# A change to a kernel

A Trainium2 kernel in raw Bass for eight cores. Each change is traced through the code before it is run; then its result is given, and at the end why.

## The inputs

From the reference program:

~~~python
kernel_name = 'mk_seq_preln_d2_jaxref_1024_8afe0c'
~~~

The reference program's inputs, by name, type and shape, before any split over the cores:

~~~text
L0_attn_x: float32 [8, 2048, 1024]
L0_attn_W_DQ: float32 [512, 64]
L0_attn_W_UQ: float32 [64, 512]
L0_attn_W_DKV: float32 [1024, 64]
L0_attn_W_UKV: float32 [128, 1024]
L0_attn_W_QR: float32 [64, 64]
L0_attn_W_KR: float32 [64, 64]
L0_attn_W_O: float32 [64, 64]
L0_attn_q_norm_w: float32 [64]
L0_attn_k_norm_w: float32 [64]
L0_ffn_weight: float32 [1024, 1024]
L1_attn_W_dq: float32 [256, 1024]
L1_attn_W_uq: float32 [1024, 256]
L1_attn_W_dkv: float32 [256, 1024]
L1_attn_W_uk: float32 [1024, 256]
L1_attn_W_uv: float32 [1024, 256]
L1_attn_W_o: float32 [1024, 1024]
L1_ffn_W1: float32 [1024, 4096]
L1_ffn_b1: float32 [4096]
L1_ffn_quantum_phases: float32 [4096]
L1_ffn_quantum_weights_real: float32 [4096]
L1_ffn_quantum_weights_imag: float32 [4096]
L1_ffn_W2: float32 [4096, 1024]
L1_ffn_b2: float32 [1024]
~~~

## The kernel

This version passes the check below. Parts that the changes do not touch are left out, as marked.

~~~python
import itertools
import math
import numpy as np
import concourse.bass as bass
import concourse.mybir as mybir
from concourse.bass_utils import run_bass_kernel_spmd
F32 = mybir.dt.float32
BF16 = mybir.dt.bfloat16
AF = mybir.ActivationFunctionType
OP = mybir.AluOpType
AX = mybir.AxisListType
T = 2048
D = 1024
NCH = 8
NQ = 4
QW = 512
# ... lines 17 to 29 left out
LO, HI = slice(0, 64), slice(64, 128)
# ... lines 31 to 34 left out
    def up(self, *step):
        self.n += 1
        assert (self.name, *step) not in self.counted
        self.counted[(self.name, *step)] = self.n
        return self.sem, 1
# ... lines 40 to 43 left out
    def at(self, *step):
        return self.sem, self.known[(self.name, *step)] if self.known else 1
def pair_steps():
    out = []
    for c in range(NCH):
        for qq in range(NQ):
# ... lines 50 to 52 left out
STEP = pair_steps()
NSTEP = len(STEP)
FIRST = {s[5]: n for n, s in enumerate(STEP) if s[2] == 0}
LAST = {s[5]: n for n, s in enumerate(STEP) if s[2] == 4 * s[1] + 3}
E_TURN = list(itertools.accumulate((1 if s[2] else 0 for s in STEP), initial=0))
E_USER = {E_TURN[n]: n for n, s in enumerate(STEP) if s[2]}
# ... lines 59 to 66 stand in the diff
        return None
    return (w - 2 + (t - 4) // 3, (t - 4) % 3) if qq == 2 else (w - 2 if qq == 1 else w - 1, t - 4)
class Kernel:
    def __init__(self, known):
        self.nc = bass.Bass("TRN2", target_bir_lowering=False, dynamic_dma_scratch_size=1024)
        self.counted = {}
        self.known = known
        self.declare_dram()
        self.allocate()
    def sig(self, name):
        return Sig(self.nc, name, self.counted, self.known)
    def declare_dram(self):
        self.dr = {}
        for name, shape, dt in (
# ... lines 81 to 87 left out
            self.dr[name] = self.nc.dram_tensor(name, shape, dt, kind="ExternalInput").ap()
        self.y_out = self.nc.dram_tensor("y_out", [T, D], F32, kind="ExternalOutput").ap()
# ... lines 90 to 93 left out
    def allocate(self):
        K = 1024
        self.XA = self.sb("XA", [128, NCH, T])
        self.X = [self.XA[:, c, :] for c in range(NCH)]
# ... lines 98 to 102 left out
        self.ALL1 = self.sb("ALL1", [128, 128])
        self.SM = self.sb("SM", [128, 64])
# ... lines 105 to 113 left out
        self.PSA = self.nc.alloc_psum_tensor("PS", [128, 8 * QW], F32)
        self.PS = [self.PSA[:, QW * i:QW * (i + 1)] for i in range(8)]
# ... lines 116 to 127 left out
        self.EQT, self.EKT, self.WOE2, self.BO, self.G2 = (
            self.ov(nm, [128, 128], F32, 90 * K + 512 * i) for i, nm in enumerate(("EQT", "EKT", "WOE2", "BO", "G2")))
# ... lines 130 to 141 left out
        self.SQ0, self.LNT0, self.RS0 = (
            (first[:], self.SCR[:, 1024 * i:1024 * (i + 1)]) for i, first in enumerate((self.SQ, self.LNT, self.RS)))
# ... lines 144 to 171 left out
        self.QK, self.VP = (qk0, qk1), (vp0, vp1)
        self.ZA, self.REC, self.TMP, self.LNZ = (za0, za1), (rec0, rec1), (tmp0, tmp1), (lnz0, self.TMPE)
# ... lines 174 to 203 left out
    def pe_entry(self, e):
# ... lines 205 to 208 left out
        self.pe_l0a_ov(e)
        self.pe_spread0(e, 0)
        self.pe_x(e, 2)
        self.pe_spread0(e, 1)
# ... lines 213 to 224 stand in the diff
    def pe_x(self, e, g):
        for c in range(NCH):
            n = 8 * g + c
            if n >= 4:
# ... lines 229 to 236 left out
    def pe_spread0(self, e, g):
        e.wait_ge(*self.pool.at("ones"))
        e.wait_ge(*self.dve.at("dge", g))
        if g:
            e.wait_ge(*self.act.at("rb", 0, g - 1))
        for k in range(2):
            mm = e.matmul(self.PS[4 + k][:], self.ALL1[:], self.DGE[g % 2][:, QW * k:QW * (k + 1)], start=True, stop=True)
        mm.then_inc(*self.pe.up("stats", g))
    def act_entry(self, e):
        e.wait_ge(*self.pool.at("ones"))
        e.activation(self.SM[:, 6:7], self.SM[:, 5:6], AF.Ln)
        self.act_x(e, 0)
        self.act_x(e, 1)
        self.act_stats(e, 0)
        self.act_x(e, 2)
        self.act_stats(e, 1)
        self.act_unit(e, 0, 0, 0)
# ... lines 254 to 264 stand in the diff
            n = 8 * g + c
            if n % 4 != 3:
                e.wait_ge(*self.pe.at("xT", n))
                e.activation(self.X[c][:, QW * g:QW * (g + 1)], self.PS[n % 4][:], AF.Copy).then_inc(*self.act.up("x", n))
# ... lines 269 to 271 left out
        e.activation(rs, self.MV[:, 8 * g + 1:8 * (g + 1):2], AF.Ln, bias=self.SM[:, 5:6]).then_inc(*self.act.up("rsd_ln", g))
        e.wait_ge(*self.act.at("rsd_ln", g))
        e.activation(rs, rs, AF.Exp, scale=-0.5).then_inc(*self.act.up("rsd", g))
    def act_stats(self, e, g):
        cols = slice(QW * g, QW * (g + 1))
        e.wait_ge(*self.pe.at("stats", g))
        e.activation(self.MU[:, cols], self.PS[4][:], AF.Copy)
        e.activation(self.RBC[:, cols], self.PS[5][:], AF.Copy).then_inc(*self.act.up("rb", 0, g))
    def dve_entry(self, e):
        for g in range(NQ):
# ... lines 282 to 292 left out
            for n in (8 * g + 3, 8 * g + 7):
                e.wait_ge(*self.pe.at("xT", n))
                e.tensor_copy(self.X[n % 8][:, QW * g:QW * (g + 1)], self.PS[3][:]).then_inc(*self.dve.up("x", n))
            if g == 1:
                self.dve_l0a_ov(e)
# ... lines 298 to 305 stand in the diff
        e.wait_ge(*self.dve.at("mv", g))
        e.wait_ge(*self.act.at("rsd", g))
        for i in range(4):
            tt = 4 * g + i
# ... lines 310 to 320 stand in the diff
        L, cols = ln // 2, slice(QW * qq, QW * (qq + 1))
        m, q = self.ln_banks(ln, qq)
        e.wait_ge(*self.pool.at("squares", L, 28 + qq))
        if qq >= 2:
# ... lines 325 to 329 left out
        for qq in which:
            self.act_ln_mean(e, ln, qq)
        for qq in which:
            self.act_ln_rstd(e, ln, qq)
    def pe_ln(self, e, qq):
        cols = slice(QW * qq, QW * (qq + 1))
# ... lines 336 to 341 left out
        for c in range(NCH):
            e.wait_ge(*self.pool.at("ff0", qq, c))
            e.matmul(self.PS[m][:], self.MEAN1[:], self.X[c][:, cols], start=(c == 0), stop=(c == 7))
# ... lines 345 to 349 left out
    def act_ln_squares(self, e, qq):
        for c in range(NCH):
            if c >= 2:
                e.wait_ge(*self.pe.at("ln_q", qq, c - 2))
            elif qq:
                e.wait_ge(*(self.pe.at("ln", 2, qq - 1) if c else self.pe.at("ln_q", qq - 1, 6)))
            e.wait_ge(*self.pool.at("ff0", qq, c))
            e.activation((self.RBF, self.TMPE)[c % 2], self.X[c][:, QW * qq:QW * (qq + 1)], AF.Square).then_inc(*self.act.up("ln_sq", qq, c))
    def act_ln_mean(self, e, ln, qq):
        cols = slice(QW * qq, QW * (qq + 1))
        m = self.ln_banks(ln, qq)[0]
        e.wait_ge(*self.pe.at("ln", ln, qq))
        e.activation(self.MU[:, cols], self.PS[m][:], AF.Copy).then_inc(*self.act.up("mu", ln, qq))
        e.activation(self.SA[:, cols], self.PS[m][:], AF.Square).then_inc(*self.act.up("ln_mu2", ln, qq))
    def act_ln_rstd(self, e, ln, qq):
        cols = slice(QW * qq, QW * (qq + 1))
        e.wait_ge(*self.dve.at("ln_var", ln, qq))
        e.activation(self.SA[:, cols], self.SA[:, cols], AF.Ln).then_inc(*self.act.up("ln_ln", ln, qq))
# ... lines 368 to 371 left out
    def dve_lnv(self, e, ln, qq):
        cols = slice(QW * qq, QW * (qq + 1))
        e.wait_ge(*self.act.at("ln_mu2", ln, qq))
        e.scalar_tensor_tensor(self.SA[:, cols], self.PS[self.ln_banks(ln, qq)[1]][:], LN_EPS, self.SA[:, cols],
                               OP.add, OP.subtract).then_inc(*self.dve.up("ln_var", ln, qq))
# ... lines 377 to 399 stand in the diff
        if u:
# ... lines 401 to 412 stand in the diff
                    e.wait_ge(*s)
    def pe_unit(self, e, L, c, u):
        self.pe_banks_free(e, L, c, u)
        if L:
            self.pe_unit1(e, c, u)
        else:
            self.pe_unit0(e, c, u)
    def pe_bsum(self, e, L, c):
# ... lines 421 to 426 stand in the diff
        if L:
            for u in range(N_UNIT[L]):
                self.pe_unit(e, L, 0, u)
        self.pe_bsum(e, L, 0)
        for n in range(0, NSTEP + 6, 2):
            for i in (n, n + 1):
                if i < NSTEP:
                    self.pe_scores(e, L, i)
            for i in (n - 2, n - 1):
                if 0 <= i < NSTEP:
                    self.pe_values(e, L, i)
            if n == NSTEP + 2:
# ... lines 439 to 442 left out
            if 4 <= n < NSTEP + 4 and n - 3 == LAST[STEP[n - 3][5]]:
                self.pe_zsum(e, L, STEP[n - 3][5])
            c, g = n // 40 + 1, n % 40 // 2
            if c < NCH:
                if UNIT_AT[L][g] is not None:
                    self.pe_unit(e, L, c, UNIT_AT[L][g])
                if g == BOUND_AT[L]:
                    self.pe_bsum(e, L, c)
        for qq in range(2, NQ):
            self.pe_lnf(e, 2 * L + 1, qq)
    def e_tile(self, L, n):
        return self.EB[E_TURN[n] % 4] if STEP[n][2] else self.ZA[L][STEP[n][5] % 2]
    def pe_scores(self, e, L, n):
        c, qq, t, kc, q0, w = STEP[n]
        qk, s = self.QK[L][c % 2], n % 2
        if n >= 2:
            e.wait_ge(*self.act.at("exp", L, n - 2))
        if n % 40 == 0:
            if L:
                e.wait_ge(*self.act.at("copy", 1, c, 3))
# ... lines 463 to 509 stand in the diff
                    self.act_square(e, L, sums_at(n)[0])
            if n == NSTEP + 2:
# ... lines 512 to 523 stand in the diff
        c, cols = w // 4, slice(QW * (w % 4), QW * (w % 4 + 1))
        e.wait_ge(*self.pool.at("xadd", L, w))
        if w > 4:
            e.wait_ge(*self.pool.at("squares", L, w - 1))
        e.activation(self.PT[:] if c else self.SQA[:, cols], self.X[c][:, cols], AF.Square).then_inc(*self.act.up("square", L, w))
    def act_exp(self, e, L, n):
        c, qq, t, kc, q0, w = STEP[n]
        if n % 40 == 0:
            e.wait_ge(*self.dve.at("negc", L, c))
        if t == 0 and w >= 2:
            e.wait_ge(*self.pe.at("Z", L, w - 2))
        if t and E_TURN[n] >= 4:
            prev = E_USER[E_TURN[n] - 4]
            e.wait_ge(*self.pe.at("PV", L, prev))
            e.wait_ge(*self.dve.at("zadd", L, prev))
        e.wait_ge(*self.pe.at("S", L, n))
# ... lines 540 to 549 stand in the diff
        e.activation(self.REC[L][:], self.LNZ[L][:], AF.Exp, scale=-1.0).then_inc(*self.act.up("rz", L, w))
    def pool_attn(self, e, L):
        if L == 0:
            for v in range(NQ):
                self.pool_nc(e, 0, v)
                if v:
                    self.pool_qmul(e, 0, v - 1)
            self.pool_qmul(e, 0, 3)
            for v in range(NQ):
                self.pool_nc(e, 1, v)
        for n in range(NSTEP):
            c, qq, t, kc, q0, w = STEP[n]
            if t < 4:
                tri = self.e_tile(L, n)[:, :, q0:q0 + 128]
                e.wait_ge(*self.act.at("exp", L, n))
                e.affine_select(tri, tri, [[0, 2], [1, 128]], OP.is_ge, 0.0, base=0, channel_multiplier=-1).then_inc(*self.pool.up("sel", L, n))
            if t == 3 and w:
                self.pool_xadd(e, L, w - 1)
            if sums_at(n):
                self.pool_sums(e, L, *sums_at(n))
# ... lines 570 to 577 stand in the diff
        for k in range(3):
            self.pool_sums(e, L, 31, k)
    def pool_sums(self, e, L, w, k):
        c, cols = w // 4, slice(QW * (w % 4), QW * (w % 4 + 1))
        x, s, q = self.X[c][:, cols], self.SA[:, cols], self.SQA[:, cols]
        if k == 0 and c:
# ... lines 584 to 586 left out
            e.tensor_tensor(s, s if c > 1 else self.X[0][:, cols], x, OP.add).then_inc(*self.pool.up("sum", L, w))
        if k == 2 and c:
# ... lines 589 to 591 left out
            e.tensor_tensor(q, q, self.PT[:], OP.add).then_inc(*self.pool.up("squares", L, w))
    def pool_xadd(self, e, L, w):
        x = self.X[w // 4][:, QW * (w % 4):QW * (w % 4 + 1)]
        e.wait_ge(*self.dve.at("ctx", L, w))
        e.tensor_tensor(x, x, self.TMP[L][w % 2][:], OP.add).then_inc(*self.pool.up("xadd", L, w))
    def dve_attn(self, e, L):
        if L:
            for p in range(8):
# ... lines 600 to 613 stand in the diff
                    self.dve_unit1(e, c, g)
                else:
                    self.dve_unit0(e, c, g)
                if g == BOUND_AT[L] - 1:
                    self.dve_bsq(e, L, c)
                if g == BOUND_AT[L]:
                    self.dve_negc(e, L, c)
# ... lines 621 to 633 stand in the diff
            self.dve_bmax(e, 1, c, 2 * u)
            self.dve_bmax(e, 1, c, 2 * u + 1)
    def dve_zadd(self, e, L, n):
        c, qq, t, kc, q0, w = STEP[n]
        if t == 0:
            return
        z = self.ZA[L][w % 2][:, :, q0:QW]
        e.wait_ge(*(self.pool.at("sel", L, n) if t < 4 else self.act.at("exp", L, n)))
        if t == 1:
            e.wait_ge(*self.pe.at("PV", L, n - 1))
# ... lines 644 to 654 stand in the diff
        else:
            e.wait_ge(*(self.dve.at("kadd", c, p - 4) if p >= 4 else self.pool.at("qmul", c, p)))
        col = 32 + 8 * (c % 2) + p
        e.tensor_reduce(self.SM[:, col:col + 1], self.QK[L][c % 2][:, p // 4, QW * (p % 4):QW * (p % 4 + 1)], AX.X, OP.max,
                        apply_absolute_value=True).then_inc(*self.dve.up("bmax", L, c, p))
    def dve_bsq(self, e, L, c):
        i = c % 2
        e.wait_ge(*self.dve.at("bmax", L, c, 7))
        e.tensor_reduce(self.SM[:, 48 + 2 * i:50 + 2 * i], self.SM[:, 32 + 8 * i:40 + 8 * i].rearrange("p (a b) -> p a b", a=2), AX.X, OP.max).then_inc(*self.dve.up("bmax2", L, c))
        e.wait_ge(*self.dve.at("bmax2", L, c))
        e.tensor_tensor(self.SM[:, 52 + 2 * i:54 + 2 * i], self.SM[:, 48 + 2 * i:50 + 2 * i], self.SM[:, 48 + 2 * i:50 + 2 * i], OP.mult).then_inc(*self.dve.up("bsq", L, c))
    def dve_negc(self, e, L, c):
        i = c % 2
        e.wait_ge(*self.pe.at("bsum", L, c))
        e.tensor_reduce(self.SM[:, 58 + i:59 + i], self.PS[6][0:128, 0:2], AX.X, OP.add).then_inc(*self.dve.up("bsum2", L, c))
        e.wait_ge(*self.dve.at("bsum2", L, c))
        if c >= 2:
            e.wait_ge(*self.act.at("exp", L, 40 * (c - 1) - 1))
        e.tensor_scalar(self.SM[:, 56 + i:57 + i], self.SM[:, 58 + i:59 + i], -0.5, -43.0, OP.mult, OP.max).then_inc(*self.dve.up("negc", L, c))
    def sp_l0a(self, e):
        e.wait_ge(*self.dve.at("diag"))
        for i, tn in enumerate((self.EQT, self.EKT, self.WOE2, self.G2)):
            e.dma_start(out=tn[64:128, 64:128], in_=self.STG[:, 64 * i:64 * (i + 1)]).then_inc(*self.diag_ld.up16("all"))
    def pool_ones(self, e):
# ... lines 679 to 681 left out
        e.memset(self.SM[:, 5:6], LN_EPS).then_inc(*self.pool.up("ones"))
# ... lines 683 to 687 left out
        e.memset(self.BO[64:128, 64:128], 1.0).then_inc(*self.pool.up("blocks"))
# ... lines 689 to 691 left out
        for ch in range(4):
            e.matmul(self.PS[6][0:64, 0:64], self.W_DQ[:, 64 * ch:64 * (ch + 1)], self.W_UQ[:, 64 * ch:64 * (ch + 1)], start=(ch == 0), stop=(ch == 3))
        for ch in range(8):
            e.matmul(self.PS[6][0:64, 64:128], self.W_DKV[:, 64 * ch:64 * (ch + 1)], self.W_UKV[:, 128 * ch:128 * ch + 64], start=(ch == 0), stop=(ch == 7))
        for ch in range(8):
            mm = e.matmul(self.PS[6][0:64, 128:192], self.W_UKV[:, 128 * ch + 64:128 * (ch + 1)], self.W_DKV[:, 64 * ch:64 * (ch + 1)], start=(ch == 0), stop=(ch == 7))
        mm = e.matmul(self.PS[6][0:64, 192:256], self.W_KR, self.W_QR, start=True, stop=True)
# ... lines 699 to 707 left out
    def dve_l0a_ov(self, e):
# ... lines 709 to 713 left out
        for i, tn in enumerate((self.EQT, self.EKT, self.WOE2, self.G2)):
# ... lines 715 to 717 left out
        e.tensor_single_scalar(self.SM[:, 3:4], self.QNW, HD ** -0.5, OP.mult).then_inc(*self.dve.up("sm3"))
        e.wait_ge(*self.dve.at("sm3"))
        e.tensor_tensor(self.SM[:, 2:3], self.SM[:, 3:4], self.KNW, OP.mult).then_inc(*self.dve.up("w0a"))
    def pool_nc(self, e, c, v):
        cols = slice(QW * v, QW * (v + 1))
# ... lines 723 to 727 left out
        if c >= 2:
            e.wait_ge(*self.pe.at("unit", c - 2, 11))
        e.tensor_tensor(nc, self.X[c][:, cols], self.MU[:, cols], OP.subtract).then_inc(*self.pool.up("nc_sub", c, v))
# ... lines 731 to 775 stand in the diff
            before = n - 1 if c else v - 2
            if before >= 0:
                e.wait_ge(*self.pool.at("qmul", before // 4, before % 4))
# ... lines 779 to 800 stand in the diff
            e.dma_start(out=self.WPA[:, 256 * ch:256 * (ch + 1)], in_=self.dr["wuq1"][128 * ch:128 * (ch + 1), :]).then_inc(*self.wpa_ld.up16("uq"))
        for ch in range(4):
            e.dma_start(out=self.W0[ch][:], in_=self.dr["w0T"][128 * ch:128 * (ch + 1), :]).then_inc(*self.w0_ld[ch].up16(ch))
        e.wait_ge(*self.pe.at("PV", 0, 279))
        for ch in range(8):
            e.dma_start(out=self.WPB[:, 256 * ch:256 * (ch + 1)], in_=self.dr["wuk1"][128 * ch:128 * (ch + 1), :]).then_inc(*self.wpb_ld.up16("uk"))
        e.wait_ge(*self.pool.at("xadd", 0, 31))
        for ch in range(4, 8):
# ... lines 809 to 811 left out
        for ch in range(2):
            e.dma_start(out=self.WPA[:, 1024 * ch:1024 * (ch + 1)], in_=self.dr["wdq1"][128 * ch:128 * (ch + 1), :]).then_inc(*self.wpa_ld.up16("dq"))
        for ch in range(8):
# ... lines 815 to 822 left out
        for k, (nm, nch) in enumerate((("b1", 32), ("b2", 8), ("qwr", 32), ("th1", 32), ("qwi", 32))):
# ... lines 824 to 830 left out
    def pe_latent_a(self, e):
# ... lines 832 to 835 left out
        e.wait_ge(*self.dve.at("bsum2", 0, 7))
# ... lines 837 to 841 left out
    def act_latent_a(self, e):
        e.wait_ge(*self.pe.at("at", 1))
        for m in range(2):
            e.activation(self.AT[m][:], self.PS[6][:, 256 * m:256 * (m + 1)], AF.Copy).then_inc(*self.act.up("at", m))
    def pe_l0f(self, e):
        e.wait_ge(*self.dve.at("wabs", 7))
        e.matmul(self.PS[7][0:128, 0:8], self.ALL1[:], self.SM[:, 20:28], start=True, stop=True).then_inc(*self.pe.up("wsum"))
# ... lines 849 to 876 left out
        for qq in range(NQ):
# ... lines 878 to 894 left out
    def pe_spread(self, e, qq):
# ... lines 896 to 898 left out
        e.matmul(self.PS[6][:], self.ALL1[:], self.DG[0][:], start=True, stop=True).then_inc(*self.pe.up("rab", qq))
# ... lines 900 to 902 left out
        e.matmul(self.PS[7][:], self.ALL1[:], self.DG[1][:], start=True, stop=True).then_inc(*self.pe.up("asb", qq))
    def pe_ff0(self, e, qq, ms):
        for m in ms:
# ... lines 906 to 911 left out
            for kc in range(8):
                if m == 0:
                    e.wait_ge(*self.dve.at("aq", qq, kc))
                    if qq == 0:
                        e.wait_ge(*self.dve.at("wq", kc))
# ... lines 917 to 919 left out
    def act_l0f(self, e):
        for m in range(2):
            e.wait_ge(*self.pe.at("kef", m))
            for nn in range(2):
                e.activation(self.KEF[m][:, 512 * nn:512 * (nn + 1)], self.PS[2 + nn][:], AF.Copy).then_inc(*self.act.up("kef", m, nn))
        self.act_abs(e, 0)
        for nn in range(2):
            e.wait_ge(*self.pe.at("vef", nn, 1))
            for m in range(2):
                e.activation(self.VEF[m][:, 512 * nn:512 * (nn + 1)], self.PS[2 + m][:], AF.Copy).then_inc(*self.act.up("vef", nn, m))
            if nn == 0:
                self.act_asb(e, 0)
        for qq in (1, 2):
# ... lines 933 to 939 left out
        for qq in (1, 2, 3):
# ... lines 941 to 953 left out
    def act_asb(self, e, qq):
# ... lines 955 to 957 left out
        e.activation(self.ASB[qq % 2][:], self.PS[7][:], AF.Copy).then_inc(*self.act.up("asb", qq))
    def pool_l0f(self, e):
        for qq in range(NQ):
# ... lines 961 to 966 left out
    def pool_centre(self, e, qq, c):
        cols = slice(QW * qq, QW * (qq + 1))
# ... lines 969 to 974 left out
        e.tensor_tensor(self.DC[qq % 2][c], self.X[c][:, cols], self.MU[:, cols], OP.subtract).then_inc(*self.pool.up("dc", qq, c))
    def pool_ff0(self, e, qq):
        for m in range(NCH):
            x = self.X[m][:, QW * qq:QW * (qq + 1)]
            e.wait_ge(*self.dve.at("ff0", qq, m))
            e.tensor_tensor(x, x, self.SC[2 + m % 2][:], OP.add).then_inc(*self.pool.up("ff0", qq, m))
    def dve_l0f(self, e):
        for ch in range(8):
            e.wait_ge(*self.w0_ld[ch].at(ch))
            e.tensor_reduce(self.SM[:, 20 + ch:21 + ch], self.W0[ch][:], AX.X, OP.add, apply_absolute_value=True).then_inc(*self.dve.up("wabs", ch))
        e.wait_ge(*self.pe.at("wsum"))
        e.tensor_reduce(self.SM[:, 28:29], self.PS[7][0:128, 0:8], AX.X, OP.add).then_inc(*self.dve.up("wmean"))
        e.wait_ge(*self.dve.at("wmean"))
        e.tensor_scalar(self.SM[:, 29:30], self.SM[:, 28:29], 1.0 / (1024.0 * 1024.0), 1e-8, OP.mult, OP.add).then_inc(*self.dve.up("wscale"))
# ... lines 989 to 991 left out
        e.tensor_single_scalar(self.SM[:, 19:20], self.SM[:, 29:30], -1.0 / 127.0, OP.mult).then_inc(*self.dve.up("wthr"))
        e.wait_ge(*self.dve.at("wthr"))
        for ch in range(8):
# ... lines 995 to 997 left out
            e.tensor_scalar(up[:], self.W0[ch][:], self.SM[:, 30:31], None, OP.is_gt).then_inc(*self.dve.up("wup", ch))
            e.wait_ge(*self.dve.at("wup", ch))
            e.scalar_tensor_tensor(self.WQ[:, 1024 * ch:1024 * (ch + 1)], self.W0[ch][:], self.SM[:, 31:32], up[:], OP.is_lt, OP.subtract).then_inc(*self.dve.up("wq", ch))
        self.dve_amax(e, 0)
        self.dve_scales(e, 0)
        for qq in range(NQ):
# ... lines 1004 to 1008 left out
            for m in range(NCH):
# ... lines 1010 to 1018 left out
                e.tensor_tensor(self.SC[2 + m % 2][:], self.PS[m % 3][:], self.ASB[qq % 2][:], OP.mult).then_inc(*self.dve.up("ff0", qq, m))
    def dve_amax(self, e, qq):
        cols = slice(QW * qq, QW * (qq + 1))
# ... lines 1022 to 1032 left out
        e.tensor_tensor(am[:], am[:], self.RBC[:, cols], OP.mult).then_inc(*self.dve.up("amr", qq))
    def dve_scales(self, e, qq):
# ... lines 1035 to 1038 left out
        e.tensor_reduce(self.SM[:, a], self.PS[4][:].rearrange("p (i t) -> p i t", i=4), AX.X, OP.max).then_inc(*self.dve.up("am", qq))
        e.wait_ge(*self.dve.at("am", qq))
        e.tensor_single_scalar(self.SM[:, a], self.SM[:, a], 1e-8, OP.add).then_inc(*self.dve.up("ascale", qq))
        e.wait_ge(*self.dve.at("ascale", qq))
        e.reciprocal(self.SM[:, r], self.SM[:, a])
        e.tensor_scalar_mul(self.SM[:, s], self.SM[:, a], self.SM[:, 19:20]).then_inc(*self.dve.up("ainv", qq))
        e.wait_ge(*self.dve.at("ainv", qq))
        e.tensor_single_scalar(self.SM[:, r], self.SM[:, r], 127.0, OP.mult).then_inc(*self.dve.up("a127", qq))
# ... lines 1047 to 1053 left out
    def dve_quant(self, e, qq):
        cols = slice(QW * qq, QW * (qq + 1))
# ... lines 1056 to 1058 left out
        e.tensor_tensor(self.FBC[:], self.PS[6][:], self.RBC[:, cols], OP.mult).then_inc(*self.dve.up("fb", qq))
        e.wait_ge(*self.dve.at("fb", qq))
        for c in range(NCH):
            d = self.DC[qq % 2][c]
            e.tensor_tensor(d, d, self.FBC[:], OP.mult).then_inc(*self.dve.up("z", qq, c))
# ... lines 1064 to 1069 left out
            e.tensor_scalar(self.AQW[qq % 2][:, QW * c:QW * (c + 1)], d, MAGIC, MAGIC, OP.add, OP.subtract).then_inc(*self.dve.up("aq", qq, c))
    def sp_l1a(self, e):
        e.wait_ge(*self.dve.at("aq", 3, 7))
        for ch in range(8):
            e.dma_start(out=self.WA[0][:, 256 * ch:256 * (ch + 1)], in_=self.dr["wdq1T"][128 * ch:128 * (ch + 1), :]).then_inc(*self.w1a_ld.up16("down"))
        e.wait_ge(*self.pe.at("ff0", 3, 7))
        for ch in range(8):
            e.dma_start(out=self.WA[1][:, 256 * ch:256 * (ch + 1)], in_=self.dr["wdkv1T"][128 * ch:128 * (ch + 1), :]).then_inc(*self.w1a_ld.up16("down"))
        e.wait_ge(*self.dve.at("ff0", 3, 7))
        for ch in range(2):
            e.dma_start(out=self.WUQT[:, 1024 * ch:1024 * (ch + 1)], in_=self.dr["wuq1T"][128 * ch:128 * (ch + 1), :]).then_inc(*self.w1b_ld.up16("up"))
    def act_l1a(self, e):
        e.wait_ge(*self.w1b_ld.at("up"))
        e.activation(self.WUQT[:], self.WUQT[:], AF.Copy, scale=0.125).then_inc(*self.act.up("wuqt"))
    def pe_l1a_down(self, e):
        e.wait_ge(*self.w1a_ld.at("down"))
        for qq in range(NQ):
# ... lines 1087 to 1098 left out
        for qq in range(NQ):
# ... lines 1100 to 1108 left out
    def dve_xn1(self, e, qq, c):
        cols = slice(QW * qq, QW * (qq + 1))
# ... lines 1111 to 1116 left out
        e.tensor_tensor(t[:], self.X[c][:, cols], self.MU[:, cols], OP.subtract).then_inc(*self.dve.up("xs1", qq, c))
        e.wait_ge(*self.dve.at("xs1", qq, c))
        e.tensor_tensor(t[:], t[:], self.RBC[:, cols], OP.mult).then_inc(*self.dve.up("xn1", qq, c))
    def pe_unit1(self, e, c, u):
# ... lines 1121 to 1123 left out
        for i in range(2):
# ... lines 1125 to 1133 left out
            else:
                for j in range(4):
                    kc = 4 * v + j
# ... lines 1137 to 1140 left out
    def act_unit1(self, e, c, u):
        cols = slice(1024 * (u % 2), 1024 * (u % 2 + 1))
        dst = self.VP[1][c % 2][:, cols] if u >= 4 else self.QK[1][c % 2][:, u // 2, cols]
        e.wait_ge(*self.pe.at("unit1", c, u))
        e.activation(dst, self.PSA[:, 6 * QW:8 * QW], AF.Copy).then_inc(*self.act.up("copy", 1, c, u))
# ... lines 1146 to 1151 left out
    def dve_l1f_angles(self, e):
# ... lines 1153 to 1158 left out
        e.scalar_tensor_tensor(A[:, 64:96], V[:, 64:96], 0.1, V[:, 0:32], OP.mult, OP.add).then_inc(*self.dve.up("angles"))
        e.wait_ge(*self.dve.at("angles"))
        e.tensor_single_scalar(N, A, INV2PI, OP.mult).then_inc(*self.dve.up("angles_t"))
        e.wait_ge(*self.dve.at("angles_t"))
        e.tensor_scalar(N, N, MAGIC, MAGIC, OP.add, OP.subtract).then_inc(*self.dve.up("angles_n"))
        e.wait_ge(*self.dve.at("angles_n"))
        e.scalar_tensor_tensor(A, N, -TPI_HI, A, OP.mult, OP.add).then_inc(*self.dve.up("angles_hi"))
        e.wait_ge(*self.dve.at("angles_hi"))
        e.scalar_tensor_tensor(A, N, -TPI_LO, A, OP.mult, OP.add).then_inc(*self.dve.up("angles_lo"))
        e.wait_ge(*self.dve.at("angles_lo"))
        e.tensor_single_scalar(V[:, 0:32], A[:, 64:96], INV2PI, OP.mult).then_inc(*self.dve.up("offsets"))
# ... lines 1170 to 1172 left out
    def dve_l1f_phases(self, e):
# ... lines 1174 to 1176 left out
        e.tensor_tensor(S[:, 32:64], S[:, 224:256], V[:, 104:136], OP.mult).then_inc(*self.dve.up("ph_a"))
        e.wait_ge(*self.dve.at("ph_a"))
        e.tensor_tensor(S[:, 0:32], S[:, 0:32], S[:, 32:64], OP.add).then_inc(*self.dve.up("ph_b"))
        e.wait_ge(*self.dve.at("ph_b"))
        e.scalar_tensor_tensor(V[:, 32:64], S[:, 0:32], 0.1, V[:, 32:64], OP.mult, OP.mult).then_inc(*self.dve.up("phases"))
    def sp_l1f(self, e):
        e.wait_ge(*self.pe.at("PV", 1, 279))
# ... lines 1184 to 1199 left out
    def act_wh(self, e, g):
        if g < 64 * NQ:
# ... lines 1202 to 1204 left out
            e.activation(self.WH[g % 3][:], self.WF[g % 3][:], AF.Copy).then_inc(*self.act.up("wh", g))
# ... lines 1206 to 1209 left out
    def act_turns(self, e, qq, fc):
# ... lines 1211 to 1214 left out
        e.activation(self.TB[n % 4][:], self.PS[fc % 4][:], AF.Identity, bias=self.VEC[:, fc:fc + 1],
                     scale=0.1 * INV2PI).then_inc(*self.act.up("turns", n))
# ... lines 1217 to 1219 left out
    def act_ach(self, e, n):
        qq, fc = n // NFC, n % NFC
# ... lines 1222 to 1224 left out
        e.activation(self.ACH[:, QW * fc:QW * (fc + 1)], self.TB[n % 4][:], AF.Copy).then_inc(*self.act.up("ach", n))
    def act_xnh(self, e, qq, c):
# ... lines 1227 to 1229 left out
        e.activation(self.XNH[:, QW * c:QW * (c + 1)], self.XT[c % 2][:], AF.Copy).then_inc(*self.act.up("xnh", qq, c))
# ... lines 1231 to 1317 left out
        cols = slice(QW * qq, QW * (qq + 1))
# ... lines 1319 to 1333 left out
        for qq in range(NQ):
# ... lines 1335 to 1342 left out
        for qq in range(NQ):
# ... lines 1344 to 1362 left out
        for kc in range(8):
# ... lines 1364 to 1467 left out
def _host_inputs(inputs, core):
    f32 = np.float32
    x = np.ascontiguousarray(np.asarray(inputs["L0_attn_x"])[core]).astype(
        f32, copy=False)
# ... lines 1472 to 1517 left out
~~~

## The check

Each version is built for the chip and then run in the instruction-level simulator with its race detector on. The run must end, and the outputs must be finite and agree with the reference within bounds. A version can fail by a data race, a semaphore race, a deadlock, NaN or inf, wrong values, a read of memory that it has not written, or a refusal by the build. The simulator fills memory that was never written with NaN and refuses most reads of bytes that still belong to an earlier tile.

## Change 1, to the kernel above

~~~diff
--- before.py
+++ after.py
@@ -59,8 +59,12 @@
 UNIT_AT = ((None, None, 0, None, 1, 2, 3, None, 4, 5, 6, 7, 8, None, 9, 10, 11, None, None, None),
            (None, None, 0, None, 1, None, 2, None, 3, None, None, None, 4, None, None, None, 5, None, None, None))
 N_UNIT = (12, 6)
+KIND0 = (("raw", 0), ("ss", 0), ("raw", 1), ("ss", 1), ("g", 0), ("v", 0),
+         ("raw", 2), ("ss", 2), ("raw", 3), ("ss", 3), ("g", 1), ("v", 1))
+FIRST_PAIR_AFTER = {1: 0, 4: 1, 3: 2, 6: 4, 5: 3, 7: 6, 8: 5, 10: 7, 9: 8, 11: 9}
 BOUND_AT = (18, 14)
 Z_AT = [(LAST[w] + 3) // 2 for w in range(32)]
+WINDOW_ENDED = {LAST[w]: w for w in range(32)}
 def sums_at(n):
     c, qq, t, kc, q0, w = STEP[n]
     if w < 2 or not 4 <= t < (10 if qq == 2 else 7):
@@ -213,12 +217,12 @@
         self.pe_unit(e, 0, 0, 0)
         self.pe_x(e, 3)
         self.pe_unit(e, 0, 0, 1)
+        self.pe_unit(e, 0, 0, 2)
+        self.pe_spread0(e, 2)
+        self.pe_unit(e, 0, 0, 4)
         self.pe_unit(e, 0, 0, 3)
-        self.pe_spread0(e, 2)
-        self.pe_unit(e, 0, 0, 2)
-        self.pe_unit(e, 0, 0, 4)
         self.pe_spread0(e, 3)
-        for u in (6, 5, 7, 9, 8, 10, 11):
+        for u in (6, 5, 7, 8, 10, 9, 11):
             self.pe_unit(e, 0, 0, u)
     def x_turned(self, n):
         return self.dve if n % 4 == 3 else self.act
@@ -254,11 +258,10 @@
         self.act_x(e, 3)
         self.act_unit(e, 0, 0, 1)
         self.act_stats(e, 2)
+        self.act_unit(e, 0, 0, 2)
         self.act_unit(e, 0, 0, 3)
-        self.act_unit(e, 0, 0, 2)
-        self.act_unit(e, 0, 0, 4)
         self.act_stats(e, 3)
-        for u in (6, 5, 7, 9, 8, 10, 11):
+        for u in (6, 5, 7, 8, 9, 11):
             self.act_unit(e, 0, 0, u)
     def act_x(self, e, g):
         for c in range(NCH):
@@ -298,8 +301,12 @@
             if g == 0:
                 e.wait_ge(*self.ident_ld.at("i"))
             self.dve_diag(e, g)
-        for v in range(NQ):
-            self.dve_unit0_first(e, v)
+        for h in range(2):
+            for v in (2 * h, 2 * h + 1):
+                self.dve_kmul(e, 0, v)
+            for v in (2 * h, 2 * h + 1):
+                self.dve_kadd(e, 0, v)
+            self.dve_bmax0(e, 0, h)
     def dve_diag(self, e, g):
         if g >= 2:
             e.wait_ge(*self.pe.at("stats", g - 2))
@@ -310,11 +317,6 @@
             e.tensor_scalar_mul(self.DGE[g % 2][:, 128 * i:128 * (i + 1)], self.I128[:], self.MV[:, 2 * tt:2 * tt + 1])
             mm = e.tensor_scalar_mul(self.DGE[g % 2][:, QW + 128 * i:QW + 128 * (i + 1)], self.I128[:], self.RSD[:, tt:tt + 1])
         mm.then_inc(*self.dve.up("dge", g))
-    def dve_unit0_first(self, e, v):
-        self.dve_kmul(e, 0, v)
-        self.dve_kadd(e, 0, v)
-        self.dve_bmax(e, 0, 0, v)
-        self.dve_bmax(e, 0, 0, 4 + v)
     def ln_banks(self, ln, qq):
         return (3, 5) if ln == 2 else (2 * (qq % 2), 2 * (qq % 2) + 1)
     def pe_lnf(self, e, ln, qq):
@@ -377,23 +379,21 @@
     def units_done(self, L, c, u):
         if L:
             return [self.act.at("copy", 1, c, u)]
-        if u % 3 == 0:
-            return [self.act.at("sq", c, u // 3)]
-        if u % 3 == 1:
-            return [self.act.at("lnr", c, u // 3)]
-        return [self.act.at("v", c, u // 3), self.dve.at("kadd", c, u // 3)]
-    def banks0(self, c, v):
-        return 2 if c == 0 and v % 2 else 6
+        kind, v = KIND0[u]
+        if kind == "g":
+            return [self.dve.at("kadd", c, 2 * v + 1)]
+        return [self.act.at({"raw": "sq", "ss": "lnr", "v": "v"}[kind], c, v)]
+    def banks0(self, c, u):
+        return 2 if c == 0 and u in (2, 3, 5, 8, 9, 11) else 6
+    def z_read(self, L, g):
+        w = max((w for w in range(32) if Z_AT[w] <= g), default=None)
+        return [] if w is None else [self.dve.at("zs", L, w)]
     def pe_banks_free(self, e, L, c, u):
         if L == 0 and c == 0:
-            v = u // 3
-            if u % 3:
-                for s in self.units_done(0, 0, u - 1):
+            if u in FIRST_PAIR_AFTER:
+                for s in self.units_done(0, 0, FIRST_PAIR_AFTER[u]):
                     e.wait_ge(*s)
-            elif v >= 2:
-                for s in self.units_done(0, 0, u - 4):
-                    e.wait_ge(*s)
-            elif v == 1:
+            elif u == 2:
                 e.wait_ge(*self.act.at("x", 30))
                 e.wait_ge(*self.dve.at("x", 31))
             return
@@ -401,12 +401,10 @@
             for s in self.units_done(L, c, u - 1):
                 e.wait_ge(*s)
         if c:
-            g = 20 * (c - 1) + UNIT_AT[L].index(u)
+            for s in self.z_read(L, 20 * (c - 1) + UNIT_AT[L].index(u)):
+                e.wait_ge(*s)
             if UNIT_AT[L].index(u) > BOUND_AT[L]:
                 e.wait_ge(*self.dve.at("bsum2", L, c))
-            for w in range(32):
-                if Z_AT[w] < g and (w == 31 or Z_AT[w + 1] >= g):
-                    e.wait_ge(*self.act.at("lnz", L, w))
             if u == 0:
                 e.wait_ge(*self.dve.at("bsum2", L, c - 1))
                 for s in self.units_done(L, c - 1, N_UNIT[L] - 1):
@@ -421,6 +419,8 @@
         e.wait_ge(*self.dve.at("bsq", L, c))
         last = N_UNIT[L] - 1 if c == 0 or not L else 4
         for s in self.units_done(L, c, last):
+            e.wait_ge(*s)
+        for s in self.z_read(L, 20 * (c - 1) + BOUND_AT[L]):
             e.wait_ge(*s)
         e.matmul(self.PS[6][0:128, 0:2], self.ALL1[:], self.SM[:, 52 + 2 * (c % 2):54 + 2 * (c % 2)], start=True, stop=True).then_inc(*self.pe.up("bsum", L, c))
     def pe_attn(self, e, L):
@@ -463,47 +463,46 @@
             else:
                 e.wait_ge(*self.dve.at("kadd", c, 3))
                 e.wait_ge(*self.pool.at("qmul", c, 3))
-                e.wait_ge(*self.act.at("v", c, 3))
-        for half, rows in enumerate((LO, HI)):
-            mm = e.matmul(self.PSA[:, 1024 * s + 512 * half + q0:1024 * s + 512 * (half + 1)],
-                          qk[rows, 1, 128 * kc:128 * (kc + 1)], qk[rows, 0, QW * qq + q0:QW * (qq + 1)],
-                          start=True, stop=True)
+                e.wait_ge(*self.act.at("v", c, 1))
+        for k0, keys in ((0, LO), (64, HI)):
+            for half, rows in enumerate((LO, HI)):
+                mm = e.matmul(self.PSA[keys, 1024 * s + 512 * half + q0:1024 * s + 512 * (half + 1)],
+                              qk[rows, 1, 128 * kc + k0:128 * kc + k0 + 64], qk[rows, 0, QW * qq + q0:QW * (qq + 1)],
+                              start=True, stop=True)
         mm.then_inc(*self.pe.up("S", L, n))
     def pe_values(self, e, L, n):
         c, qq, t, kc, q0, w = STEP[n]
         if t == 0:
-            if w >= 2:
-                e.wait_ge(*self.dve.at("ctx", L, w - 2))
+            if w:
+                e.wait_ge(*self.dve.at("csum", L, w - 1))
             if qq == 0:
-                e.wait_ge(*(self.act.at("copy", 1, c, 5) if L else self.act.at("v", c, 3)))
+                e.wait_ge(*(self.act.at("copy", 1, c, 5) if L else self.act.at("v", c, 1)))
         e.wait_ge(*(self.pool.at("sel", L, n) if t < 4 else self.act.at("exp", L, n)))
         for half, rows in enumerate((LO, HI)):
-            mm = e.matmul(self.PS[4 + w % 2][rows, q0:QW], self.VP[L][c % 2][:, 128 * kc + 64 * half:128 * kc + 64 * (half + 1)],
-                          self.e_tile(L, n)[:, half, q0:QW], start=(t == 0), stop=(t == 4 * qq + 3))
+            for i, keys in enumerate((LO, HI)):
+                mm = e.matmul(self.PS[4 + i][rows, q0:QW], self.VP[L][c % 2][keys, 128 * kc + 64 * half:128 * kc + 64 * (half + 1)],
+                              self.e_tile(L, n)[keys, half, q0:QW], start=(t == 0), stop=(t == 4 * qq + 3))
         mm.then_inc(*self.pe.up("PV", L, n))
     def pe_zsum(self, e, L, w):
         if w:
-            e.wait_ge(*self.act.at("lnz", L, w - 1))
-        g = Z_AT[w]
-        c = g // 20 + 1
-        if c < NCH:
-            u = max((v for v in UNIT_AT[L][:g % 20] if v is not None), default=None)
-            if u is not None:
-                for s in self.units_done(L, c, u):
-                    e.wait_ge(*s)
-        if w % 4 == 3 or w < 2:
-            if w // 4 + (w % 4 == 3) < NCH:
-                for s in self.units_done(L, w // 4 + (w % 4 == 3), N_UNIT[L] - 1):
-                    e.wait_ge(*s)
+            e.wait_ge(*self.dve.at("zs", L, w - 1))
+        c, g = Z_AT[w] // 20 + 1, Z_AT[w] % 20
+        begun = [u for u in UNIT_AT[L][:g] if u is not None] if c < NCH else []
+        for s in self.units_done(L, c, begun[-1]) if begun else self.units_done(L, min(c, NCH) - 1, N_UNIT[L] - 1):
+            e.wait_ge(*s)
+        e.wait_ge(*self.dve.at("bsum2", L, c if c < NCH and g > BOUND_AT[L] else min(c, NCH) - 1))
+        if L == 0 and w == 31:
+            e.wait_ge(*self.act.at("at", 1))
         e.wait_ge(*self.dve.at("zadd", L, LAST[w]))
         for half, rows in enumerate((LO, HI)):
-            mm = e.matmul(self.PS[7][rows, :], self.ALL1[:, 0:64], self.ZA[L][w % 2][:, half, :], start=True, stop=True)
+            for i, keys in enumerate((LO, HI)):
+                mm = e.matmul(self.PS[6 + i][rows, :], self.ALL1[keys, 0:64], self.ZA[L][w % 2][keys, half, :], start=True, stop=True)
         mm.then_inc(*self.pe.up("Z", L, w))
     def act_attn(self, e, L):
         if L:
             for u in range(N_UNIT[L]):
                 self.act_unit(e, L, 0, u)
-        for n in range(NSTEP + 6):
+        for n in range(NSTEP + 8):
             if n < NSTEP:
                 self.act_exp(e, L, n)
                 if sums_at(n) and sums_at(n)[1] == 1:
@@ -512,12 +511,11 @@
                 if L == 0:
                     self.act_latent_a(e)
                 self.act_lnf(e, 2 * L + 1, (0, 1))
-            if n % 2:
-                if 4 <= n < NSTEP + 4 and n - 3 >= 0 and n - 4 < NSTEP and n - 4 == LAST[STEP[n - 4][5]]:
-                    self.act_rz(e, L, STEP[n - 4][5])
-                c, g = n // 40 + 1, n % 40 // 2
-                if c < NCH and UNIT_AT[L][g] is not None:
-                    self.act_unit(e, L, c, UNIT_AT[L][g])
+            if n - 6 in WINDOW_ENDED:
+                self.act_rz(e, L, WINDOW_ENDED[n - 6])
+            c, g = n // 40 + 1, n % 40 // 2
+            if n % 2 and c < NCH and UNIT_AT[L][g] is not None:
+                self.act_unit(e, L, c, UNIT_AT[L][g])
         self.act_square(e, L, 31)
         self.act_lnf(e, 2 * L + 1, (2, 3))
     def act_square(self, e, L, w):
@@ -540,10 +538,8 @@
         src = self.PSA[:, 1024 * (n % 2):1024 * (n % 2 + 1)].rearrange("p (h q) -> p h q", h=2)
         e.activation(self.e_tile(L, n)[:, :, q0:QW], src[:, :, q0:QW], AF.Exp, bias=self.SM[:, 56 + c % 2:57 + c % 2]).then_inc(*self.act.up("exp", L, n))
     def act_rz(self, e, L, w):
-        e.wait_ge(*self.pe.at("Z", L, w))
-        if w:
-            e.wait_ge(*self.act.at("rz", L, w - 1))
-        e.activation(self.LNZ[L][:], self.PS[7][:], AF.Ln).then_inc(*self.act.up("lnz", L, w))
+        e.wait_ge(*self.dve.at("zs", L, w))
+        e.activation(self.LNZ[L][:], self.LNZ[L][:], AF.Ln).then_inc(*self.act.up("lnz", L, w))
         e.wait_ge(*self.act.at("lnz", L, w))
         if w:
             e.wait_ge(*self.dve.at("ctx", L, w - 1))
@@ -570,8 +566,8 @@
             if L == 0 and n % 2:
                 g = n % 40 // 2
                 u = UNIT_AT[0][g - 1] if g else None
-                if c + 1 < NCH and u is not None and u % 3 == 1:
-                    self.pool_qmul(e, c + 1, u // 3)
+                if c + 1 < NCH and u is not None and KIND0[u][0] == "ss":
+                    self.pool_qmul(e, c + 1, KIND0[u][1])
                 if c + 2 < NCH and g in (3, 7, 13, 18):
                     self.pool_nc(e, c + 2, (3, 7, 13, 18).index(g))
         self.pool_xadd(e, L, 31)
@@ -600,14 +596,18 @@
                 self.dve_bmax(e, 1, 0, p)
         self.dve_bsq(e, L, 0)
         self.dve_negc(e, L, 0)
-        for n in range(NSTEP + 6):
+        for n in range(NSTEP + 8):
+            if n - 1 in WINDOW_ENDED:
+                self.dve_csum(e, L, WINDOW_ENDED[n - 1])
             if n < NSTEP:
                 self.dve_zadd(e, L, n)
             if n == NSTEP + 2:
                 for qq in range(2):
                     self.dve_lnv(e, 2 * L + 1, qq)
-            if n % 2 and 4 <= n < NSTEP + 4 and n - 4 == LAST[STEP[n - 4][5]]:
-                self.dve_ctx(e, L, STEP[n - 4][5])
+            if n - 4 in WINDOW_ENDED:
+                self.dve_zs(e, L, WINDOW_ENDED[n - 4])
+            if n - 7 in WINDOW_ENDED:
+                self.dve_ctx(e, L, WINDOW_ENDED[n - 7])
             c, g = n // 40 + 1, n % 40 // 2
             if c < NCH and n % 2:
                 if L:
@@ -621,13 +621,18 @@
         for qq in range(2, NQ):
             self.dve_lnv(e, 2 * L + 1, qq)
     def dve_unit0(self, e, c, g):
-        u = UNIT_AT[0][g]
-        if u is not None and u % 3 == 1:
-            self.dve_kmul(e, c, u // 3)
-        if u is not None and u % 3 == 2:
-            self.dve_kadd(e, c, u // 3)
-            self.dve_bmax(e, 0, c, u // 3)
-            self.dve_bmax(e, 0, c, 4 + u // 3)
+        kind, v = KIND0[UNIT_AT[0][g]] if UNIT_AT[0][g] is not None else (None, None)
+        if kind == "ss":
+            self.dve_kmul(e, c, v)
+        if kind == "g":
+            self.dve_kadd(e, c, 2 * v)
+            self.dve_kadd(e, c, 2 * v + 1)
+        if kind == "v":
+            self.dve_bmax0(e, c, v)
+    def dve_bmax0(self, e, c, h):
+        for v in (2 * h, 2 * h + 1):
+            self.dve_bmax(e, 0, c, v)
+            self.dve_bmax(e, 0, c, 4 + v)
     def dve_unit1(self, e, c, g):
         u = UNIT_AT[1][g]
         if u is not None and u < 4:
@@ -644,11 +649,21 @@
         else:
             e.wait_ge(*self.dve.at("zadd", L, n - 1))
         e.tensor_tensor(z, z, self.e_tile(L, n)[:, :, q0:QW], OP.add).then_inc(*self.dve.up("zadd", L, n))
-    def dve_ctx(self, e, L, w):
-        e.wait_ge(*self.act.at("rz", L, w))
+    def dve_csum(self, e, L, w):
+        e.wait_ge(*self.pe.at("PV", L, LAST[w]))
         if w >= 2:
             e.wait_ge(*self.pool.at("xadd", L, w - 2))
-        e.tensor_tensor(self.TMP[L][w % 2][:], self.PS[4 + w % 2][:], self.REC[L][:], OP.mult).then_inc(*self.dve.up("ctx", L, w))
+        e.tensor_reduce(self.TMP[L][w % 2][:], self.PSA[:, 4 * QW:6 * QW].rearrange("p (h q) -> p q h", h=2), AX.X, OP.add).then_inc(*self.dve.up("csum", L, w))
+    def dve_zs(self, e, L, w):
+        e.wait_ge(*self.pe.at("Z", L, w))
+        if w:
+            e.wait_ge(*self.act.at("rz", L, w - 1))
+        e.tensor_reduce(self.LNZ[L][:], self.PSA[:, 6 * QW:8 * QW].rearrange("p (h q) -> p q h", h=2), AX.X, OP.add).then_inc(*self.dve.up("zs", L, w))
+    def dve_ctx(self, e, L, w):
+        t = self.TMP[L][w % 2]
+        e.wait_ge(*self.act.at("rz", L, w))
+        e.wait_ge(*self.dve.at("csum", L, w))
+        e.tensor_tensor(t[:], t[:], self.REC[L][:], OP.mult).then_inc(*self.dve.up("ctx", L, w))
     def dve_bmax(self, e, L, c, p):
         if L:
             e.wait_ge(*self.act.at("copy", 1, c, p // 2))
@@ -731,45 +746,54 @@
         e.wait_ge(*self.pool.at("nc_sub", c, v))
         e.tensor_tensor(nc, nc, self.RBC[:, cols], OP.mult).then_inc(*self.pool.up("nc", c, v))
     def pe_unit0(self, e, c, u):
-        v = u // 3
+        kind, v = KIND0[u]
         nc = self.NC[c % 2]
-        b = self.banks0(c, v)
+        b = self.banks0(c, u)
         sq = self.SQ0[1 if b == 2 else 0]
         cols = slice(QW * v, QW * (v + 1))
         if c == 0 and u == 0:
             e.wait_ge(*self.diag_ld.at("all"))
             e.wait_ge(*self.dve.at("w0a"))
             e.wait_ge(*self.pool.at("blocks"))
-        if u % 3 == 0:
+        turns = ((0, LO), (1, HI), (1, LO), (0, HI))
+        if kind == "raw":
             e.wait_ge(*self.pool.at("nc", c, v))
-            e.matmul(self.PS[b][:], self.EQT[:], nc[:, cols], start=True, stop=True)
-            mm = e.matmul(self.PS[b + 1][:], self.EKT[:], nc[:, cols], start=True, stop=True)
-        elif u % 3 == 1:
-            for i in range(2):
-                mm = e.matmul(self.PS[b + i][:], self.BO[:], sq[:, QW * i:QW * (i + 1)], start=True, stop=True)
+            for i, hd in turns:
+                mm = e.matmul(self.PS[b + i][hd, :], (self.EQT, self.EKT)[i][hd, hd], nc[hd, cols], start=True, stop=True)
+        elif kind == "ss":
+            for i, hd in turns:
+                mm = e.matmul(self.PS[b + i][hd, :], self.BO[hd, hd], sq[hd, QW * i:QW * (i + 1)], start=True, stop=True)
+        elif kind == "g":
+            e.wait_ge(*self.pool.at("nc", c, 2 * v + 1))
+            for i, hd in turns:
+                mm = e.matmul(self.PS[b + i][hd, :], self.G2[hd, hd], nc[hd, QW * (2 * v + i):QW * (2 * v + i + 1)], start=True, stop=True)
         else:
-            e.matmul(self.PS[b][:], self.G2[:], nc[:, cols], start=True, stop=True)
-            for i in range(4):
-                mm = e.matmul(self.PS[b + 1][:, 128 * i:128 * (i + 1)], nc[:, QW * v + 128 * i:QW * v + 128 * (i + 1)], self.WOE2[:], start=True, stop=True)
+            for ch in range(8):
+                for t0, tok in ((0, LO), (64, HI)):
+                    for i, hd in enumerate((LO, HI)):
+                        k0 = 128 * (8 * v + ch) + t0
+                        mm = e.matmul(self.PS[b + i][tok, 64 * ch:64 * (ch + 1)], nc[hd, k0:k0 + 64], self.WOE2[hd, hd], start=True, stop=True)
         mm.then_inc(*self.pe.up("unit", c, u))
     def act_unit(self, e, L, c, u):
         if L:
             self.act_unit1(e, c, u)
             return
-        v = u // 3
+        kind, v = KIND0[u]
+        if kind == "g":
+            return
         cols = slice(QW * v, QW * (v + 1))
-        b = self.banks0(c, v)
+        b = self.banks0(c, u)
         both = self.PSA[:, b * QW:(b + 2) * QW]
         alt = 1 if b == 2 else 0
         e.wait_ge(*self.pe.at("unit", c, u))
         if c == 0 and u == 0:
             e.wait_ge(*self.dve.at("mv", 1))
-        if c == 0 and u == 2:
+        if c == 0 and u == 5:
             e.wait_ge(*self.dve.at("mv", 2))
-        if u % 3 == 0:
+        if kind == "raw":
             e.activation(self.QK[0][c % 2][:, :, cols], both.rearrange("p (h q) -> p h q", h=2), AF.Copy).then_inc(*self.act.up("raw", c, v))
             e.activation(self.SQ0[alt], both, AF.Square).then_inc(*self.act.up("sq", c, v))
-        elif u % 3 == 1:
+        elif kind == "ss":
             n = 4 * c + v
             e.activation(self.LNT0[alt], both, AF.Ln, bias=self.SM[:, 4:5], scale=1.0 / HD).then_inc(*self.act.up("lnr", c, v))
             e.wait_ge(*self.act.at("lnr", c, v))
@@ -779,22 +803,23 @@
                 e.wait_ge(*self.dve.at("kmul", before // 4, before % 4))
             e.activation(self.RS0[alt], self.LNT0[alt], AF.Exp, scale=-0.5).then_inc(*self.act.up("rs", c, v))
         else:
-            e.activation(self.VP[0][c % 2][:, cols], self.PS[b + 1][:], AF.Copy).then_inc(*self.act.up("v", c, v))
+            out = self.VP[0][c % 2][:, 1024 * v:1024 * (v + 1)].rearrange("p (k h d) -> p h k d", h=2, d=64)
+            e.activation(out, both.rearrange("p (h k d) -> p h k d", h=2, d=64), AF.Copy).then_inc(*self.act.up("v", c, v))
     def pool_qmul(self, e, c, v):
         q = self.QK[0][c % 2][:, 0, QW * v:QW * (v + 1)]
         e.wait_ge(*self.act.at("rs", c, v))
-        e.tensor_tensor(q, q, self.RS0[self.banks0(c, v) == 2][:, 0:QW], OP.mult).then_inc(*self.pool.up("qmul", c, v))
+        e.tensor_tensor(q, q, self.RS0[c == 0 and v % 2][:, 0:QW], OP.mult).then_inc(*self.pool.up("qmul", c, v))
     def dve_kmul(self, e, c, v):
         k = self.QK[0][c % 2][:, 1, QW * v:QW * (v + 1)]
         e.wait_ge(*self.act.at("rs", c, v))
-        e.scalar_tensor_tensor(k, k, self.SM[:, 2:3], self.RS0[self.banks0(c, v) == 2][:, QW:2 * QW], OP.mult, OP.mult).then_inc(*self.dve.up("kmul", c, v))
+        e.scalar_tensor_tensor(k, k, self.SM[:, 2:3], self.RS0[c == 0 and v % 2][:, QW:2 * QW], OP.mult, OP.mult).then_inc(*self.dve.up("kmul", c, v))
     def dve_kadd(self, e, c, v):
         k = self.QK[0][c % 2][:, 1, QW * v:QW * (v + 1)]
-        e.wait_ge(*self.pe.at("unit", c, 3 * v + 2))
+        e.wait_ge(*self.pe.at("unit", c, 4 if v < 2 else 10))
         e.wait_ge(*self.dve.at("kmul", c, v))
-        e.scalar_tensor_tensor(k, self.PS[self.banks0(c, v)][:], self.SM[:, 3:4], k, OP.mult, OP.add).then_inc(*self.dve.up("kadd", c, v))
+        e.scalar_tensor_tensor(k, self.PS[6 + v % 2][:], self.SM[:, 3:4], k, OP.mult, OP.add).then_inc(*self.dve.up("kadd", c, v))
     def sp_l0f(self, e):
-        e.wait_ge(*self.act.at("v", 7, 3))
+        e.wait_ge(*self.act.at("v", 7, 1))
         e.wait_ge(*self.dve.at("kmul", 7, 3))
         e.wait_ge(*self.pool.at("qmul", 7, 3))
         for ch in range(8):
~~~

### Trace

1. Hunks in order.
- Constants: `KIND0` regroups the twelve layer-0 units; `FIRST_PAIR_AFTER` and `WINDOW_ENDED` are new.
- PE and ACT entry: the first pair's units are reordered, banks 2/3 and 6/7.
- DVE entry: kmul, kadd and bmax by halves.
- `units_done`, `banks0`, `z_read`, `pe_banks_free`, `pe_bsum`: waits for banks 6/7 now name `zs`.
- `pe_scores`, `pe_values`, `pe_zsum`: split into 64x64 tiles; values take banks 4 and 5 by key half, Z takes 6 and 7.
- `act_attn`, `act_rz`: rz moves to LAST+6 and works on LNZ in place.
- `pool_attn`: qmul picked by `KIND0`.
- `dve_attn`: `csum` at LAST+1, `zs` at LAST+4, `ctx` at LAST+7.
- `pe_unit0`, `act_unit` and helpers: split matmuls, V copied 1024 columns at a time; `sp_l0f` names `v` 1.

2. First-pair banks. By `banks0`, units 0, 1, 4, 6, 7, 10 use banks 6/7 and units 2, 3, 5, 8, 9, 11 use 2/3. The chain in 6/7 is 0→1→4→6→7→10 and in 2/3 is 2→3→5→8→9→11; the dictionary has exactly those pairs, and unit 2 waits for `x` 30 and 31, the last users of banks 2 and 3. Closed.

3. Does the first-pair order stall? PE issues 0, 1, 2, spread 2, 4, 3, spread 3, 6, 5, 7, 8, 10, 9, 11; ACT takes 0, 1, stats 2, 2, 3, stats 3, 6, 5, 7, 8, 9, 11. Unit 4 needs `nc` (0,1), which Pool makes before qmul 0. Unit 6 needs kadd (0,1), which needs unit 4 and `rs` (0,1) from ACT unit 3, ahead of stats 3. Units 7 and 9 wait for kmul and qmul two windows back, both reachable. Nothing circular here.

4. Row tiles and PSUM banks. The Trainium skill's PSUM page says two TensorE writes from different row tiles of one tiling mode collide in one bank × quadrant. In scores, row half 0 writes bank 2s and half 1 bank 2s+1. In values and Z, key half i writes bank 4+i or 6+i. In the V units, head i writes b+i. In raw, ss and g both row tiles touch one bank, but LO writes partitions 0-63 and HI 64-127, so quadrants differ. `start=True` in values comes once per bank and quadrant pair at t=0. These closures hold for the measured quadrant rule.

5. Are banks 4/5 reused safely? Each window now overwrites both. Values at t=0 wait for `csum` of w-1, which DVE issues at LAST[w-1]+1, before that iteration's zadd. For w=0 that is iteration 4, while PE values 4 come at PE n=6. Ordered and reachable.

6. Are banks 6/7 shared safely by Z and the units? For w=0, LAST is 3 and Z_AT is 3; `pe_zsum` waits for unit 0 of pair 1 (`sq` (1,0)) and `bsum2` (0,0), and unit 1 at g=4 waits for `zs` 0. For w=3, LAST is 39, Z_AT is 21, so c=2, g=1, nothing begun: it waits for unit 11 of pair 1 and `bsum2` (0,1). For w=31, Z_AT is 161, clamped to pair 7, plus `at` 1. The latent matmul's own waits are partly left out. Its PE position is left out too.

7. Steps and windows for the timing. `LAST` is t = 4qq+3, so windows have 4, 8, 12 and 16 steps and a pair has 40, agreeing with `n % 40`. The loops are c then qq, and `w // 4` is the pair. So w=0 is steps 0-3, w=1 4-11, w=2 12-23, w=3 24-39, w=4 40-43, w=5 44-51.

8. The moved `ctx` against Pool. Pool, per step: `if t == 3 and w: self.pool_xadd(e, L, w - 1)`, whose first line is `e.wait_ge(*self.dve.at("ctx", L, w))`. First trip, w=1: Pool reaches t=3 at n=7 and stops for ctx 0, which DVE issues at iteration 3+7 = 10. Before that DVE runs zadd 7, needing `sel` 7, which Pool issued just before xadd. Zadds 8, 9 and 10 have t = 4, 5, 6 and wait for `exp`, not `sel`. ACT reaches rz 0 at n=9 after zs 0 at DVE 7. So ctx 0 is reached; the first trip passes.

9. The trip at the end of a pair, where the next window has only four steps. Window 4 has t=3 at n=43. Pool issues sel 43, then xadd 3, which waits for ctx 3. `if n - 7 in WINDOW_ENDED: self.dve_ctx(...)` with LAST[3]=39 puts ctx 3 at DVE iteration 46. Which DVE instructions come before it?
- Iteration 44: csum 4, zadd 44 returns since t=0.
- Iteration 45: zadd 45 is w=5, t=1.
Its wait is `self.pool.at("sel", L, n) if t < 4`, that is sel 45.

10. Can sel 45 be issued? In `pool_attn` it belongs to n=45, behind xadd 3 at n=43 on the same queue. Pool's wait for ctx 3 blocks everything after it; DVE's wait for sel 45 blocks ctx 3, which follows it in DVE's queue. Is there any other producer? `sel` is incremented only by Pool's `affine_select`, `ctx` only by `dve_ctx`. A semaphore count reached early by other DVE instructions would need them ahead of iteration 45, and `at` names the count of ctx 3 itself. So the cycle is closed: Pool xadd 3 → DVE ctx 3 → (queue) DVE zadd 45 → Pool sel 45 → (queue) Pool xadd 3.

11. Did the older placement avoid it? The removed line issued ctx at `n - 4 == LAST`, iteration 43, with rz at ACT 43, both before step 45. The extra three iterations, 44 to 46, carry ctx 3 across the first diagonal steps of window 5. The Pool side of that pairing has no changed line. The data cannot alter this; it is program order.

12. Remaining places. `tensor_reduce` reads PSUM on VectorE, one tensor input, legal; the dtype declarations of TMP and LNZ are left out. LNZ in place on ACT waits for `zs`, and `zs` w waits for rz w-1. V units read windows 2v and 2v+1 of NC, with `nc` 2v+1 awaited by the preceding g unit.

13. Weighing. Bank sharing, unit order and first windows hold as printed. The cycle at steps 43-46 of layer 0 is certain on every schedule, and no earlier printed line fails. The run is expected to stop with Pool waiting on ctx 3 and VectorE on sel 45, with the other engines stalling behind them.

Verdict before the run: it deadlocks (chance of passing: 4 in 100).

### Result

The version deadlocked.

~~~text
DeadlockException: Deadlock detected!
simulate(): machine quiescent with 5 timeline(s) still parked — deadlock:
  Core 0: ACT waits for PL, PL waits for DVE, DVE waits for ACT.
  Core 0: ACT is stuck at I-22886 (EventSemaphore, just before kernel.py:526): pool_step (Sem140) is 48 and must be >= 49. PL I-28287 (TensorTensor, kernel.py:592) would add 1, but comes 1 instruction after I-28286, where PL is stuck; 758 more instructions would add to it.
  Core 0: PL is stuck at I-28286 (EventSemaphore, just before kernel.py:592): dve_step (Sem138) is 101 and must be >= 104. DVE I-17466 (TensorScalarPtr, kernel.py:815) would add 1, but comes 1 instruction after I-17465, where DVE is stuck; 2061 more instructions would add to it.
  Core 0: DVE is stuck at I-17465 (EventSemaphore, just before kernel.py:815): act_step (Sem139) is 105 and must be >= 110. ACT I-22887 (Activation, kernel.py:526) would add 1, but comes 1 instruction after I-22886, where ACT is stuck; 1770 more instructions would add to it.
  Core 0: PE is stuck at I-918 (EventSemaphore, just before kernel.py:769): act_step (Sem139) is 105 and must be >= 109. ACT I-22887 (Activation, kernel.py:526) would add 1, but comes 1 instruction after I-22886, where ACT is stuck; 1770 more instructions would add to it.
  Core 0: SP is stuck at I-29984 (EventSemaphore, just before kernel.py:826): act_step (Sem139) is 105 and must be >= 535. ACT I-22887 (Activation, kernel.py:526) would add 1, but comes 1 instruction after I-22886, where ACT is stuck; 1770 more instructions would add to it.
~~~

## Trying a fix

The message shows a cycle earlier than steps 9-10 of the trace. ACT (105) waits before line 526, `act_square` 2 at n=29, for Pool count 49, `xadd` 2. Pool waits for DVE 104, `ctx` 2, now at LAST[2]+7=30. DVE (101) waits at line 815, `kmul` (1,3), for ACT 110, `rs` (1,3), which follows that square; 106 square, 107 `lnz`, 108 `rz` 2, 109 `lnr` and 110 `rs` match. `rz` 2 at LAST+6=29 sits behind it too. The moved `ctx` and `rz` set it off. The repair tried here puts `xadd` behind every `sel` that DVE needs up to LAST+7, which opens the cycle at 43-46, and the sums of qq 3 behind that. Delaying those consumers keeps the new `rz` and `ctx` places.

~~~diff
--- before.py
+++ after.py
@@ -68,7 +68,8 @@
 def sums_at(n):
     c, qq, t, kc, q0, w = STEP[n]
-    if w < 2 or not 4 <= t < (10 if qq == 2 else 7):
+    t0 = 6 if qq == 3 else 4
+    if w < 2 or not t0 <= t < (10 if qq == 2 else t0 + 3):
         return None
-    return (w - 2 + (t - 4) // 3, (t - 4) % 3) if qq == 2 else (w - 2 if qq == 1 else w - 1, t - 4)
+    return (w - 2 + (t - 4) // 3, (t - 4) % 3) if qq == 2 else (w - 2 if qq == 1 else w - 1, t - t0)
 class Kernel:
     def __init__(self, known):
@@ -560,6 +561,6 @@
                 e.wait_ge(*self.act.at("exp", L, n))
                 e.affine_select(tri, tri, [[0, 2], [1, 128]], OP.is_ge, 0.0, base=0, channel_multiplier=-1).then_inc(*self.pool.up("sel", L, n))
-            if t == 3 and w:
-                self.pool_xadd(e, L, w - 1)
+            if n - 7 in WINDOW_ENDED:
+                self.pool_xadd(e, L, WINDOW_ENDED[n - 7])
             if sums_at(n):
                 self.pool_sums(e, L, *sums_at(n))
~~~

Pool issues `sel` 46 before `xadd` 3, so `ctx` 3 is reachable. `xadd` 2 falls at n=30 and its sums at 30, 31 and 32, so `act_square` 2 at 31 follows `rz` 2 and unit 9. The other sums, at 16-21 and 48-50, still follow their additions, and `xadd` 30 falls at 310. The left-out waits in `pool_sums` and `pe_latent_a`, and a race in the tiling hidden so far, remain the risk; a pass is more likely than not. Chance of passing: 72 in 100.

The patched version passed the check.

The run confirms that the patched order completes and passes the check; it was not run on a chip. The patch cures the fault and removes no wait. It gives up early work on Pool: each in-loop `xadd` comes three steps later, the sums of `qq` 3 two steps later. The two edits were tested only together. Another place to mend, not run here, would be `rz` and `ctx` at LAST+4, at the price of the change's delay.

## Why change 1 failed

The deciding rule is queue order: the Trainium skill's PSUM page calls the ScalarE, VectorE and GpSimdE queues strict FIFO, so a wait holds back everything behind it. In the original, rz 2 and ctx 2 stood at iteration 27, before the square at 29, and that protected these lines. The waits are the kernel's own, so a chip would hang too.

The trace in hindsight. The forecast of a deadlock was right, but the cycle named is not the one met first. Steps 8 to 10 gave the verdict: ctx now comes too late for Pool's xadd. The cycle that stopped the run passes through ACT's square as well, which those steps do not mention. The cycle of xadd 3, ctx 3 and sel 45 follows from the printed code, but no run reached it; the patched version avoids it, with xadd 3 at Pool step 46, behind sel 46, and ctx 3 at DVE 46.

Step 13 is false: "certain on every schedule" – the cycle at 43-46 is never reached, because Pool always stops at its step 27; "no earlier printed line fails" – ACT's iteration 29 fails, at `act_square`, which the trace never tested; "Pool waiting on ctx 3 and VectorE on sel 45" – it was ctx 2 and rs (1,3), and ACT was a link of the cycle, not an engine stalled behind it. Steps 8 and 9 pass from window 1 to window 4 and miss Pool's stop at its step 27. Step 6 left latent waits to unprinted lines.

To carry over. When a producer is moved later in one or more in-order queues, check every consumer that kept its place, in each engine's loop: here Pool's xadd and ACT's square against the new iterations of rz and ctx, including the order inside one iteration.
